# A change to a kernel

A Trainium2 kernel in raw Bass. Each change is traced through the code before it is run; then its result is given, and at the end why.

## The inputs

From the reference program:

~~~python
kernel_name = 'mk_lm_tower_d2_tok_ids2048_r4_cb4768'
~~~

The reference program's inputs, by name, type and shape:

~~~text
x: int32 [16, 128]
L0_tok_weight: float32 [32000, 512]
L0_tok_extra: float32 [4, 512]
L0_attn_ln1_g: float32 [512]
L0_attn_ln1_b: float32 [512]
L0_attn_ln2_g: float32 [512]
L0_attn_ln2_b: float32 [512]
L0_attn_wq: float32 [512, 512]
L0_attn_bq: float32 [512]
L0_attn_wkv: float32 [512, 64]
L0_attn_bkv: float32 [64]
L0_attn_wo: float32 [512, 512]
L0_attn_bo: float32 [512]
L0_attn_wfc: float32 [512, 2048]
L0_attn_bfc: float32 [2048]
L0_attn_wproj: float32 [2048, 512]
L0_attn_bproj: float32 [512]
L0_ffn_Wg: float32 [16, 512]
L0_ffn_W1: float32 [16, 352, 512]
L0_ffn_W3: float32 [16, 352, 512]
L0_ffn_W2: float32 [16, 512, 352]
L0_ffn_Ws1: float32 [704, 512]
L0_ffn_Ws3: float32 [704, 512]
L0_ffn_Ws2: float32 [512, 704]
L1_attn_Wq: bfloat16 [512, 512]
L1_attn_bq: bfloat16 [512]
L1_attn_Wk: bfloat16 [512, 512]
L1_attn_bk: bfloat16 [512]
L1_attn_Wv: bfloat16 [512, 512]
L1_attn_bv: bfloat16 [512]
L1_attn_Wo: bfloat16 [512, 512]
L1_attn_bo: bfloat16 [512]
L1_ffn_Wg1: float32 [8, 512]
L1_ffn_Wg2: float32 [8, 8]
L1_ffn_Wup: float32 [8, 256, 512]
L1_ffn_bup: float32 [8, 256]
L1_ffn_Wdown: float32 [8, 512, 256]
L1_ffn_bdown: float32 [8, 512]
~~~

## The kernel

This version passes the check below. Parts that the changes do not touch are left out, as marked.

~~~python
from contextlib import ExitStack, contextmanager
import concourse.bass as bass
from concourse import mybir
from concourse.alu_op_type import AluOpType as ALU
ACT = mybir.ActivationFunctionType
AX = mybir.AxisListType
F32 = mybir.dt.float32
F32R = mybir.dt.float32r
BF16 = mybir.dt.bfloat16
I32 = mybir.dt.int32
U32 = mybir.dt.uint32
P = 128
D = 512
KC = D // P
TILES = 16
GT = 4
GROUPS = TILES // GT
GN = GT * P
TOKENS = TILES * P
EPS = 1e-5
OVER_FIRST = 31996
HEADS, HD = 16, 32
QUADS = 4
UH = 8
UNITS = 2 * GT
ATT0_SCALE = HD ** -0.5
# ... lines 27 to 32 stand in the diff
        self.engine, self.semaphore = engine, semaphore
        self.before, self.inside, self.turns = 0, 0, 0
    def note(self, instruction):
        instruction.then_inc(self.semaphore, 1)
        self.inside += 1
    def value(self):
        return self.turns + (self.before + self.inside)
    def settle(self, passed=None):
        self.engine.wait_ge(self.semaphore, self.value())
        if passed is not None:
            self.engine.sem_inc(passed, 1)
    @contextmanager
    def loop(self, count, each):
        self.before, self.inside = self.before + self.inside, 0
        with self.engine.Fori(0, count) as i:
            self.turns = i * each
            yield i
        assert self.inside == each, (self.inside, each)
        self.before, self.inside, self.turns = self.before + count * each, 0, 0
def wait_alone(engine, semaphore, value, passed):
    engine.wait_ge(semaphore, value)
    engine.sem_inc(passed, 1)
class Norm:
    def __init__(self, k, name):
# ... lines 57 to 62 left out
        self.passed = k.sem(f"{name}_passed")
def norm_vector(v, steps, norm, turn, source, target):
    for j in range(GT):
        steps.note(v.bn_stats(norm.stats[:, j, :], source(j)))
    steps.settle(norm.passed)
    for j in range(GT):
        steps.note(v.bn_aggr(norm.mv[:, j, :], norm.stats[:, j, :]))
    steps.settle()
    v.tensor_scalar(norm.veps[:, :], norm.mv[:, :, 1], EPS, None, ALU.add).then_inc(norm.veps_ready, 1)
    v.wait_ge(norm.rstd_ready, turn + 1)
    for j in range(GT):
        last = v.tensor_scalar(target(j), source(j), norm.mv[:, j, 0:1], norm.rstd[:, j:j + 1],
                               ALU.subtract, ALU.mult)
    return last
def norm_gpsimd(pool, k, norm, turn):
    pool.wait_ge(norm.veps_ready, turn + 1)
    pool.tensor_tensor(norm.rstd[:, :], norm.veps[:, :], k.minus_half[:, :], ALU.pow)\
        .then_inc(norm.rstd_ready, 1)
class Core:
# ... lines 82 to 84 left out
    def sb(self, name, shape, dt=F32):
        return self.scope.enter_context(self.nc.sbuf_tensor(name, shape, dt))
    def ps(self, name, shape, dt=F32):
        return self.scope.enter_context(self.nc.psum_tensor(name, shape, dt))
    def sem(self, name):
        semaphore = self.nc.alloc_semaphore(name=name)
        self.semaphores.append(semaphore)
        return semaphore
# ... lines 93 to 101 left out
def row_chunks(w):
    return w.rearrange("(c p) n -> p c n", p=P)
def constants(k):
    k.ident = k.sb("ident", [P, P])
# ... lines 106 to 108 left out
    with k.nc.Block() as block:
        @block.gpsimd
        def _(pool):
            pool.memset(k.ident[:, :], 0.0).then_inc(made, 1)
# ... lines 113 to 119 left out
def attention_first(k, d):
# ... lines 121 to 125 left out
    ln_g = k.sb("ln1_g", [P, KC])
    ln_b = k.sb("ln1_b", [P, KC])
# ... lines 128 to 137 left out
    aT = k.sb("aT", [P, KC, GN])
# ... lines 139 to 150 left out
    ps_a = ps_s[:, :, :, :].rearrange("p a b c -> p (a b c)")
    ids_in = k.sem("ids_in")
    weights_in = k.sem("att0_weights_in")
# ... lines 154 to 157 left out
    x0_ready, a_ready = k.sem("x0_ready"), k.sem("a_ready")
    residual_ready = k.sem("residual_ready")
    t_ready, aT_ready = k.sem("att0_t_ready"), k.sem("aT_ready")
# ... lines 161 to 166 left out
    with k.nc.Block() as block:
        @block.sync
        def _(sp):
            sp.dma_start(ids[:, :], d["ids"]).then_inc(ids_in, 16)
            for dst, src in ((wq, row_chunks(d["wq"])), (wk4, row_chunks(d["wk4"])), (wv, row_chunks(d["wv"])),
                             (wo, row_chunks(d["wo"]))):
                sp.dma_start(dst[:, :, :], src).then_inc(weights_in, 16)
            for dst, src in ((ln_g, d["ln1_g"]), (ln_b, d["ln1_b"]), (bq, d["bq"]), (bk4, d["bk4"]),
                             (bv_rows, d["bv"].to_broadcast([P, HD])), (bo_rows, d["bo"].to_broadcast([P, D]))):
                sp.dma_start(dst[:, :], src).then_inc(weights_in, 16)
        WEIGHTS = 16 * 10
        @block.gpsimd
        def _(pool):
# ... lines 180 to 182 left out
            pool.affine_select(out=mask[:, :], in_=mask[:, :], compare_op=ALU.is_ge, fill=MASKED, base=0,
                               pattern=[[0, GN // P], [-1, P]], channel_multiplier=1).then_inc(mask_made, 1)
# ... lines 185 to 190 left out
            def group(g):
                norm_gpsimd(pool, k, norm0, g)
                norm_gpsimd(pool, k, norm1, g)
                wait_alone(pool, a_ready, g + 1, pool_passed)
                for j in range(GT):
                    t = x[:, bass.ds(g * GT + j, 1), :].rearrange("p a n -> p (a n)")
                    last = pool.tensor_tensor(t, t, bo_rows[:, :], ALU.add)
                last.then_inc(residual_ready, 1)
            pool.wait_ge(weights_in, WEIGHTS)
# ... lines 200 to 202 left out
        def _(v):
            v.sem_inc(x1_done, FIRST)
            v.sem_inc(shifted, FIRST)
            steps = Steps(v, dve)
            v.wait_ge(ids_in, 16)
            v.tensor_scalar(over[:, :], ids[:, :], OVER_FIRST, 0, ALU.subtract, ALU.max).then_inc(over_ready, 1)
# ... lines 209 to 215 left out
            def tile(buf, g, j):
                return buf[:, bass.ds(g * GT + j, 1), :].rearrange("p a n -> p (a n)")
            def normalise(g, first):
                steps.note(norm_vector(v, steps, norm0, g, lambda j: tile(h, g, j), lambda j: tile(x, g, j)))
                steps.settle(norm0.passed)
                if not first:
                    wait_alone(v, t_ready, g * KC, norm1.passed)
                norm_vector(v, steps, norm1, g, lambda j: tile(x, g, j), lambda j: a[:, j, :])\
                    .then_inc(a_ready, 1)
            def shift(g, u):
# ... lines 226 to 229 left out
                v.tensor_tensor(prob[:, u % 2, :, :], s, top[:, u % 2, :, :].to_broadcast([P, UH, P]),
                                ALU.subtract).then_inc(shifted, 1)
            def divide(g, u):
# ... lines 233 to 237 left out
                half = u % 2
# ... lines 239 to 242 left out
            def residual(g, b):
                v.wait_ge(wo_ready, g * GT + (b + 1))
                v.tensor_tensor(tile(x, g, b), ps_m[1][:, :], tile(x, g, b), ALU.add).then_inc(x1_done, 1)
            def group(g, last):
                if not last:
                    normalise(g + 1, False)
                v.wait_ge(v_mm, g + 1)
                v.tensor_tensor(vals[:, :, 0:HD], ps_m[1][:, 0:GT * HD].rearrange("p (t n) -> p t n", t=GT),
                                bv_rows[:, :].rearrange("p (t n) -> p t n", t=1).to_broadcast([P, GT, HD]),
                                ALU.add).then_inc(v_done, 1)
                v.wait_ge(residual_ready, g + 1)
                shift(g, 0)
                shift(g, 1)
                for u in range(UNITS):
                    if u + 2 < UNITS:
                        shift(g, u + 2)
                    if u % 2 == 0 and u >= 2:
                        residual(g, u // 2 - 1)
                    divide(g, u)
                residual(g, GT - 1)
            v.wait_ge(weights_in, WEIGHTS)
# ... lines 264 to 269 left out
        def _(act):
            act.sem_inc(ot_done, FIRST)
            act.wait_ge(weights_in, WEIGHTS)
            def turn(g):
                for c in range(KC):
                    act.wait_ge(t_ready, g * KC + (c + 1))
                    act.activation(aT[:, c, :], ps_a[:, c * GN:(c + 1) * GN], ACT.Identity,
                                   bias=ln_b[:, c:c + 1], scale=ln_g[:, c:c + 1]).then_inc(aT_ready, 1)
            def group(g, last):
                for c in range(KC + 1):
                    act.wait_ge(qk_mm, g * (KC + 1) + (c + 1))
                    out, bias = (qT[:, c, :], bq[:, c:c + 1]) if c < KC else (kT[:, :], bk4[:, :])
                    act.activation(out, ps_m[c % 2][:, :], ACT.Identity, bias=bias).then_inc(qk_done, 1)
# ... lines 283 to 288 left out
                def turned_heads(b):
                    act.wait_ge(ot_ready, g * GT + (b + 1))
                    act.copy(oT[:, :, :], ps_m[0][:, :].rearrange("p (c n) -> p c n", c=KC)).then_inc(ot_done, 1)
                exponent(0)
                exponent(1)
                for u in range(UNITS):
                    act.wait_ge(pt_ready, g * UNITS + (u + 1))
                    act.copy(probT[:, u % 2, :, :], ps_t[:, :, :]).then_inc(pt_done, 1)
# ... lines 297 to 306 left out
        def _(pe):
            def turn(g, first):
                pe.wait_ge(a_ready, g + 1)
                if not first:
                    pe.wait_ge(shifted, FIRST + (g - 1) * UNITS)
                for c in range(KC):
                    for j in range(GT):
                        last = pe.transpose(ps_a[:, c * GN + j * P:c * GN + (j + 1) * P],
                                            a[:, j, c * P:(c + 1) * P], k.ident[:, :])
                    last.then_inc(t_ready, 1)
            def project(g):
                pe.wait_ge(aT_ready, (g + 1) * KC)
# ... lines 319 to 366 left out
            def turn_heads(g, b):
                pe.wait_ge(o_done, g * UNITS + 2 * (b + 1))
                for c in range(KC):
                    last = pe.transpose(ps_m[0][:, c * P:(c + 1) * P], o[:, b % 2, c * P:(c + 1) * P], k.ident[:, :])
# ... lines 371 to 376 left out
            def group(g, last):
                project(g)
                if not last:
                    turn(g + 1, False)
                    pe.wait_ge(aT_ready, (g + 2) * KC)
                pe.wait_ge(qk_done, (g + 1) * (KC + 1))
                scores(g, 0)
                scores(g, 1)
                for u in range(UNITS):
                    turn_probs(g, u)
                    even = u % 2 == 0 and u >= 2
                    if even:
                        turn_heads(g, u // 2 - 1)
                    if u + 2 < UNITS:
                        scores(g, u + 2)
                    if even:
                        output(g, u // 2 - 1)
                    weigh(g, u)
                turn_heads(g, GT - 1)
                output(g, GT - 1)
            pe.wait_ge(mask_made, 3)
            pe.wait_ge(weights_in, WEIGHTS)
            turn(0, True)
# ... lines 400 to 441 stand in the diff
                    steps.note(pool.tensor_tensor(tile(h, g, j), tile(h, g, j), tile(x, g, j), ALU.add))
                steps.settle(norm.passed)
                for j in range(GT):
                    steps.note(pool.tensor_tensor(tile(h, g, j), tile(h, g, j), bproj_rows[:, :], ALU.add))
                steps.settle()
# ... lines 447 to 522 stand in the diff
        @block.sync
        def _(sp):
            sp.dma_start(d["out"].rearrange("t p n -> p t n"), k.h[:, :, :]).then_inc(out_sent, 16)
            sp.wait_ge(out_sent, 16)
BLOCK = 2 * P
E0, TOP0, SETS0, SET_TOP0 = 16, 4, 4, 2
MID0, SHARED = 352, 704
E1, TOP1, MID1 = 8, 2, 256
def chunks(n):
    return [(c, min(P, n - c)) for c in range(0, n, P)]
class Routing:
    def __init__(self, k, name, experts, top):
        self.name, self.experts, self.top = name, experts, top
        self.blocks = (TOKENS * top + experts * (BLOCK - 1)) // BLOCK
# ... lines 537 to 543 left out
        self.rows = nc.dram_tensor(f"{name}_rows", (TOKENS, D), F32).ap()
# ... lines 545 to 554 left out
        self.before = k.sb(f"{n}_before", [P, TILES, e])
# ... lines 556 to 559 left out
        self.first = k.sb(f"{n}_first", [P, 1, e])
# ... lines 561 to 592 left out
def routing_vector(v, steps, r, w, iota=True):
# ... lines 594 to 605 left out
    v.sem_inc(w.any_ready, 1)
# ... lines 607 to 612 left out
def routing_slots(v, steps, r, w, ps_rank, ps_sum):
# ... lines 614 to 631 left out
    for i in range(1, e):
        steps.settle()
        steps.note(v.tensor_tensor(w.end[:, i:i + 1], w.end[:, i - 1:i], w.blocks[:, i:i + 1], ALU.add))
    steps.settle()
    steps.note(v.tensor_tensor(w.first[:, 0, :], w.end[:, :], w.blocks[:, :], ALU.subtract))
# ... lines 637 to 639 left out
    steps.note(v.tensor_tensor(w.place[:, :, :], rank, w.before[:, :, :], ALU.add))
    steps.settle()
    steps.note(v.tensor_scalar(w.first[:, 0, :], w.first[:, 0, :], float(BLOCK), None, ALU.mult))
    steps.note(v.tensor_reduce(w.expertf[:, :], w.past[:, :, :], AX.X, ALU.add))
    steps.settle()
    steps.note(v.tensor_tensor(w.place[:, :, :], w.place[:, :, :], w.first[:, :, :].to_broadcast([P, TILES, e]),
                               ALU.add))
    steps.note(v.tensor_scalar(r.expert[:, :], w.expertf[:, :], float(e - 1), None, ALU.min))
    for c in range(r.top):
        steps.settle()
        steps.note(v.tensor_tensor(w.product[:, :, :], w.place[:, :, :], w.chosen[:, c, :, :], ALU.mult))
        steps.settle()
        steps.note(v.tensor_reduce(w.slotf[:, :, c], w.product[:, :, :], AX.X, ALU.add))
    steps.settle()
    v.tensor_copy(r.slot[:, :, :], w.slotf[:, :, :]).then_inc(w.slot_ready, 1)
def routing_scatter(pool, r, w):
    pool.wait_ge(w.map_zeroed, 16)
    pool.wait_ge(w.slot_ready, 1)
    for t in range(TILES):
        for c in range(r.top):
            pool.indirect_dma_start(r.map, bass.IndirectOffsetOnAxis(ap=r.slot[:, t, c:c + 1].bitcast(U32), axis=0),
# ... lines 661 to 667 stand in the diff
    width = 2 * mid if gated else mid
    parts = KC + nm
    turns = (nb - 1) // 2
    spare = k.x[:, :, :].rearrange("p t n -> p (t n)")
    up = [spare[:, i * KC * width:(i + 1) * KC * width].rearrange("p (c n) -> p c n", c=KC) for i in range(2)]
    down = [k.sb(f"{n}_down{i}", [P, nm, D]) for i in range(2)]
    two = lambda name, shape: [k.sb(f"{n}_{name}{part}", shape, F32R) for part in ("", "_rest")]
    up_parts = [two(f"up_part{i}", [P, KC, width]) for i in range(2)]
    down_parts = [two(f"down_part{i}", [P, nm, D]) for i in range(2)]
    if not gated:
        up_bias = [k.sb(f"{n}_up_bias{i}", [P, nm]) for i in range(2)]
        down_bias = [k.sb(f"{n}_down_bias{i}", [P, D]) for i in range(2)]
# ... lines 680 to 686 left out
    ps_t = [k.ps(f"{n}_ps_t{i}", [P, 2, BLOCK]) for i in range(2)]
    ps_u = [k.ps(f"{n}_ps_u{i}", [P, 2, BLOCK]) for i in range(3)]
    ps_d = [k.ps(f"{n}_ps_d{i}", [P, D]) for i in range(2)]
    pair = lambda s: [k.sem(f"{n}_{s}{i}") for i in range(2)]
    up_in, rows_in, y_out = pair("up_in"), pair("rows_in"), pair("y_out")
    pick_ready, cut, cut_rest = pair("pick_ready"), pair("cut"), pair("cut_rest")
    turned, down_mm, y_ready, y1_ready = pair("turned"), pair("down_mm"), pair("y_ready"), pair("y1_ready")
    rows_cut, rows_rest = k.sem(f"{n}_rows_cut"), k.sem(f"{n}_rows_rest")
    up_mm, act_done, hid_made = k.sem(f"{n}_up_mm"), k.sem(f"{n}_act_done"), k.sem(f"{n}_hid_made")
    hid_cut, hid_rest = k.sem(f"{n}_hid_cut"), k.sem(f"{n}_hid_rest")
    LOADS = 16 * (2 if gated else 4)
    def piece(q, s):
        if s < KC:
            return up[q][:, s, :], up_parts[q][0][:, s, :], up_parts[q][1][:, s, :]
        return (down[q][:, s - KC, :], down_parts[q][0][:, s - KC, :], down_parts[q][1][:, s - KC, :])
# ... lines 702 to 709 left out
    with k.nc.Block() as block:
        @block.sync
        def _(sp):
            def load(i, q, last):
                e = sp.value_load(r.expert[0:1, bass.ds(2 * i + q, 1)], min_val=0, max_val=r.experts - 1)
                sp.wait_ge(cut_rest[q], FIRST + i * parts)
# ... lines 716 to 732 left out
        def _(pool):
            def gather(i, q, last):
                wait_alone(pool, turned[q], FIRST + i, k.passed_pool)
                pool.tensor_copy(pick[q][:, :], r.token[:, bass.ds(4 * i + 2 * q, 2)]).then_inc(pick_ready[q], 1)
# ... lines 737 to 742 left out
        def _(act):
            for s in (y_ready if gated else [hid_made]) + y_out:
                act.sem_inc(s, FIRST)
            def cut_weights(i, q, some):
                for s in some:
                    if s == 0:
                        act.wait_ge(up_in[q], LOADS * (i + 1))
                        act.wait_ge(down_mm[q], FIRST + i)
                    came, part, rest = piece(q, s)
                    act.copy(part, came).then_inc(cut[q], 1)
            def cut_rows(i, q):
                act.wait_ge(turned[q], FIRST + i + 1)
                for half in range(2):
                    act.copy(rowsT[0][:, 2 * half:2 * half + 2, :], ps_t[half][:, :, :]).then_inc(rows_cut, 1)
            def hidden(i, q, m):
# ... lines 758 to 761 left out
                else:
                    act.activation(hid[0:size, m, :], ps_u[m][0:size, 0, :], ACT.Silu,
                                   bias=up_bias[q][0:size, m:m + 1]).then_inc(hid_made, 1)
            def cut_hidden(i, q, m):
                size = mids[m][1]
                act.wait_ge(hid_made, FIRST + (2 * i + q) * nm + (m + 1))
                act.copy(hidT[0][0:size, m, :], hid[0:size, m, :]).then_inc(hid_cut, 1)
            def step(i, q, last):
                then = following(i, q)
                if not last:
                    cut_weights(*then, (0,))
                for m in range(nm):
                    hidden(i, q, m)
                    if not last and m < nm - 1:
                        cut_weights(*then, (m + 1,))
                    cut_hidden(i, q, m)
                if not last:
                    cut_rows(*then)
                    cut_weights(*then, range(nm, parts))
                act.wait_ge(y_out[q], FIRST + 16 * i)
                act.wait_ge(down_mm[q], FIRST + i + 1)
                if gated:
                    act.copy(y[q][:, 0, :], ps_d[0][:, :]).then_inc(y_ready[q], 1)
                act.wait_ge(y_ready[q], FIRST + i + 1)
                act.wait_ge(y1_ready[q], FIRST + i + 1)
                act.dma_start(r.result[bass.ds((2 * i + q) * BLOCK, BLOCK), :]
                              .rearrange("(j p) n -> p j n", p=P), y[q][:, :, :]).then_inc(y_out[q], 16)
# ... lines 789 to 792 left out
        def _(v):
            for s in ([hid_made] if gated else y_ready) + y1_ready + cut_rest:
                v.sem_inc(s, FIRST)
            def rest_of_weights(i, q, some):
                for s in some:
                    came, part, rest = piece(q, s)
                    v.wait_ge(cut[q], i * parts + (s + 1))
                    v.tensor_tensor(rest, came, part, ALU.subtract).then_inc(cut_rest[q], 1)
            def rest_of_rows(i, q):
                for half in range(2):
                    two_chunks = slice(2 * half, 2 * half + 2)
                    v.wait_ge(rows_cut, 2 * (2 * i + q) + (half + 1))
                    v.tensor_tensor(rowsT[1][:, two_chunks, :], ps_t[half][:, :, :], rowsT[0][:, two_chunks, :],
                                    ALU.subtract).then_inc(rows_rest, 1)
# ... lines 807 to 811 left out
            def rest_of_hidden(i, q, m):
                size = mids[m][1]
                v.wait_ge(hid_cut, (2 * i + q) * nm + (m + 1))
                v.tensor_tensor(hidT[1][0:size, m, :], hid[0:size, m, :], hidT[0][0:size, m, :], ALU.subtract)\
                    .then_inc(hid_rest, 1)
            def step(i, q, last):
# ... lines 818 to 842 left out
        def _(pe):
            for s in down_mm + turned:
                pe.sem_inc(s, FIRST)
            def turn(i, q):
                pe.wait_ge(rows_in[q], 32 * (i + 1))
                for c in range(KC):
                    for j in range(2):
                        last = pe.transpose(ps_t[c // 2][:, c % 2, j * P:(j + 1) * P],
                                            rows[q][:, j, c * P:(c + 1) * P], k.ident[:, :])
                last.then_inc(turned[q], 1)
            def step(i, q, last):
# ... lines 854 to 856 left out
                for m, (c, size) in enumerate(mids):
                    for side in range(2 if gated else 1):
                        first = side * mid + c
                        for a in range(KC):
                            for p, (w, x) in enumerate(PASSES):
                                mm = pe.matmul(ps_u[m][0:size, side, :], up_parts[q][w][:, a, first:first + size],
# ... lines 863 to 874 left out
                for j in range(2):
                    for m, (c, size) in enumerate(mids):
                        if j == 0:
                            pe.wait_ge(hid_rest, (2 * i + q) * nm + (m + 1))
                        for p, (w, x) in enumerate(PASSES):
                            mm = pe.matmul(ps_d[j][:, :], hidT[x][0:size, m, j * P:(j + 1) * P],
# ... lines 881 to 915 left out
def mixture_first_route(k, d):
# ... lines 917 to 923 left out
    norm = Norm(k, "norm3")
    a = k.sb("m0_a", [P, GT, D])
    aT = k.x[:, :, :].rearrange("p (c g) n -> p c (g n)", c=KC)
# ... lines 927 to 939 left out
    ps_a = [k.ps(f"m0_ps_a{i}", [P, 2, GN]) for i in range(2)]
# ... lines 941 to 943 left out
    weights_in, dve = k.sem("m0_weights_in"), k.sem("m0_dve")
    a_ready, rows_out = k.sem("m0_a_ready"), k.sem("m0_rows_out")
    t_ready, aT_ready = k.sem("m0_t_ready"), k.sem("m0_aT_ready")
# ... lines 947 to 950 left out
    WEIGHTS = 16 * 4
    with k.nc.Block() as block:
# ... lines 953 to 1070 left out
        def _(pe):
# ... lines 1072 to 1092 left out
            def shared(g):
# ... lines 1094 to 1100 left out
                for j in range(GT):
                    pe.wait_ge(added, FIRST + g * GT + max(j - 1, 0))
                    for m, (c, size) in enumerate(mids):
                        if j == 0:
                            pe.wait_ge(hid_ready, FIRST + g * nm + (m + 1))
                        mm = pe.matmul(ps_d[j % 2][:, :], hidT[0:size, m, j * P:(j + 1) * P], ws2[0:size, m, :],
# ... lines 1107 to 1122 left out
def attention_second(k, d):
    h = k.h
    raw = {n: k.sb(f"raw_{n}", [P, KC, D], BF16) for n in "qkvo"}
# ... lines 1126 to 1129 left out
    norm = Norm(k, "norm4")
    a = k.sb("a2_a", [P, GT, D])
    aT, aT_rest = k.sb("a2_aT", [P, KC, GN], F32R), k.sb("a2_aT_rest", [P, KC, GN], F32R)
# ... lines 1133 to 1142 left out
    ps_a = [k.ps(f"a2_ps_a{i}", [P, GN]) for i in range(4)]
    ps_m = [k.ps(f"a2_ps_m{i}", [P, GN]) for i in range(4)]
    weights_in, cast = k.sem("a2_weights_in"), k.sem("a2_cast")
    dve = k.sem("a2_dve")
    a_ready, t_ready, aT_ready = k.sem("a2_a_ready"), k.sem("a2_t_ready"), k.sem("a2_aT_ready")
# ... lines 1148 to 1156 left out
    with k.nc.Block() as block:
# ... lines 1158 to 1164 left out
        WEIGHTS = 16 * 8
# ... lines 1166 to 1170 left out
        def _(v):
# ... lines 1172 to 1177 left out
            def normalise(g, first):
                if not first:
                    wait_alone(v, t_ready, g * KC, norm.passed)
                norm_vector(v, steps, norm, g, lambda j: tile_of(h, g, j), lambda j: a[:, j, :]).then_inc(a_ready, 1)
# ... lines 1182 to 1214 left out
            def group(g, last):
                if not last:
                    normalise(g + 1, False)
                for j in range(GT):
                    v.wait_ge(v_mm, g * GT + (j + 1))
                    v.tensor_tensor(vals[:, j, :], ps_m[j][:, :], bv16[:, :], ALU.add).then_inc(v_added, 1)
                if not last:
                    turn_rest(g + 1)
                shift(g, 0)
                shift(g, 1)
                for b in range(GT):
                    if b >= 1:
                        heads_rest(g, b - 1)
                    divide(g, b)
                    if b + 2 < GT:
                        shift(g, b + 2)
                    if b >= 1:
                        residual(g, b - 1)
                heads_rest(g, GT - 1)
                residual(g, GT - 1)
# ... lines 1235 to 1241 left out
        def _(act):
# ... lines 1243 to 1250 left out
            def turn(g):
                for c in range(KC):
                    act.wait_ge(t_ready, g * KC + (c + 1))
                    act.copy(aT[:, c, :], ps_a[c][:, :]).then_inc(aT_ready, 1)
            def group(g, last):
                for c in range(QK):
                    act.wait_ge(qk_mm, g * QK + (c + 1))
                    out, bias = (qT, bias_q) if c < KC else (kT, bias_k)
# ... lines 1259 to 1289 left out
        def _(pe):
            def turn(g, first):
                pe.wait_ge(a_ready, g + 1)
                if not first:
                    pe.wait_ge(shifted, FIRST + (g - 1) * GT)
                    pe.wait_ge(pt_done, FIRST + (g - 1) * GT)
                for c in range(KC):
                    for j in range(GT):
                        last = pe.transpose(ps_a[c][:, j * P:(j + 1) * P], a[:, j, c * P:(c + 1) * P], k.ident[:, :])
                    last.then_inc(t_ready, 1)
            def project(g):
# ... lines 1301 to 1306 left out
                for c in range(QK):
# ... lines 1308 to 1310 left out
                    for i in range(KC):
                        for part in (aT, aT_rest):
                            mm = pe.matmul(ps_m[c % 4][:, :], w[:, i, (c % KC) * P:(c % KC + 1) * P], part[:, i, :],
                                           start=(i == 0 and part is aT), stop=(i == KC - 1 and part is aT_rest))
                    mm.then_inc(qk_mm, 1)
                for j in range(GT):
                    pe.wait_ge(qk_done, g * QK + (KC + 1 + j))
                    for i in range(KC):
                        for part in (aT, aT_rest):
                            mm = pe.matmul(ps_m[j][:, :], part[:, i, j * P:(j + 1) * P], wt["v"][:, i, :],
                                           start=(i == 0 and part is aT), stop=(i == KC - 1 and part is aT_rest))
                    mm.then_inc(v_mm, 1)
            def scores(g, b):
                if b >= 2:
                    pe.wait_ge(shifted, FIRST + g * GT + (b - 1))
                for hh in range(HEADS2):
                    for c in range(HC2):
                        mm = pe.matmul(ps_a[b % 2][:, hh * P:(hh + 1) * P], qT[:, HC2 * hh + c, b * P:(b + 1) * P],
# ... lines 1329 to 1340 left out
            def weigh(g, b):
# ... lines 1342 to 1344 left out
                for hh in range(HEADS2):
                    mm = pe.matmul(ps_m[0][:, hh * HC2 * P:(hh + 1) * HC2 * P], probT[:, b % 2, hh, :],
                                   vals[:, b, hh * HC2 * P:(hh + 1) * HC2 * P], start=True, stop=True)
                mm.then_inc(pv_ready, 1)
            def output(g, b):
# ... lines 1350 to 1352 left out
                for part in (oT, oT_rest):
                    for c in range(KC):
                        mm = pe.matmul(ps_m[2][:, :], part[:, c, :], wt["o"][:, c, :],
                                       start=(c == 0 and part is oT), stop=(c == KC - 1 and part is oT_rest))
                mm.then_inc(wo_ready, 1)
            def group(g, last):
                project(g)
                if not last:
                    turn(g + 1, False)
                    pe.wait_ge(aT_rest_ready, (g + 2) * KC)
                pe.wait_ge(qk_done, (g + 1) * QK)
                scores(g, 0)
                scores(g, 1)
                for b in range(GT + 1):
                    if b < GT:
                        turn_probs(g, b)
                    if b + 2 < GT:
                        scores(g, b + 2)
                    if b >= 1:
                        turn_heads(g, b - 1)
                    if b < GT:
                        weigh(g, b)
                    if b >= 1:
                        output(g, b - 1)
# ... lines 1377 to 1381 left out
def mixture_second_route(k, d):
# ... lines 1383 to 1386 left out
    norm = Norm(k, "norm5")
    a = k.sb("m1_a", [P, GT, D])
    aT = k.sb("m1_aT", [P, KC, GN])
# ... lines 1390 to 1392 left out
    ps_a = [k.ps(f"m1_ps_a{i}", [P, GN]) for i in range(4)]
    ps_r = k.ps("m1_ps_r", [P, GN])
    ps_q = k.ps("m1_ps_q", [P, GN])
    weights_in, dve = k.sem("m1_weights_in"), k.sem("m1_dve")
    a_ready, rows_out = k.sem("m1_a_ready"), k.sem("m1_rows_out")
    t_ready, aT_ready = k.sem("m1_t_ready"), k.sem("m1_aT_ready")
    rt_mm, rt_out, r_mm, r_out = k.sem("m1_rt_mm"), k.sem("m1_rt_out"), k.sem("m1_r_mm"), k.sem("m1_r_out")
    gap_ready, exp_ready = k.sem("m1_gap_ready"), k.sem("m1_exp_ready")
    with k.nc.Block() as block:
        @block.sync
        def _(sp):
            sp.sem_inc(rows_out, FIRST)
            sp.dma_start(wg1[:, :, :], row_chunks(d["wg1"])).then_inc(weights_in, 16)
            sp.dma_start(wg2[:, :], d["wg2"]).then_inc(weights_in, 16)
            with sp.Fori(0, GROUPS) as g:
                sp.wait_ge(a_ready, g + 1)
# ... lines 1409 to 1418 left out
        def _(v):
            steps = Steps(v, dve)
            with steps.loop(GROUPS, 2 * GT) as g:
                wait_alone(v, t_ready, FIRST + g * KC, norm.passed)
                wait_alone(v, rows_out, FIRST + 16 * g, norm.passed)
                norm_vector(v, steps, norm, g, lambda j: tile_of(h, g, j), lambda j: a[:, j, :])\
                    .then_inc(a_ready, 1)
# ... lines 1426 to 1431 left out
            v.tensor_tensor(gap[:, :, :], r.best[:, :, 1:2], r.best[:, :, 0:1], ALU.subtract).then_inc(gap_ready, 1)
# ... lines 1433 to 1447 left out
        def _(act):
            act.sem_inc(aT_ready, FIRST)
            act.sem_inc(r_out, FIRST)
            with act.Fori(0, GROUPS) as g:
                for c in range(KC):
                    act.wait_ge(t_ready, FIRST + g * KC + (c + 1))
                    act.copy(aT[:, c, :], ps_a[c][:, :]).then_inc(aT_ready, 1)
# ... lines 1455 to 1462 left out
        def _(pe):
            pe.sem_inc(t_ready, FIRST)
            pe.wait_ge(weights_in, 32)
            with pe.Fori(0, GROUPS) as g:
                pe.wait_ge(a_ready, g + 1)
                pe.wait_ge(aT_ready, FIRST + g * KC)
                for c in range(KC):
                    for j in range(GT):
                        last = pe.transpose(ps_a[c][:, j * P:(j + 1) * P], a[:, j, c * P:(c + 1) * P], k.ident[:, :])
                    last.then_inc(t_ready, 1)
                wait_alone(pe, aT_ready, FIRST + (g + 1) * KC, k.passed_pe)
                for c in range(KC):
                    mm = pe.matmul(ps_r[0:E1, :], wg1[:, c, :], aT[:, c, :], start=(c == 0), stop=(c == KC - 1))
                mm.then_inc(rt_mm, 1)
                wait_alone(pe, rt_out, g + 1, k.passed_pe)
                wait_alone(pe, r_out, FIRST + g, k.passed_pe)
                for j in range(GT):
                    mm = pe.matmul(ps_q[:, j * E1:(j + 1) * E1], tanhT[:, j * P:(j + 1) * P], wg2[:, :],
                                   start=True, stop=True)
                mm.then_inc(r_mm, 1)
# ... lines 1483 to 1491 left out
def program(nc, d, stages=9):
    with ExitStack() as whole:
# ... lines 1494 to 1501 left out
        for n, stage in enumerate(STAGES):
# ... lines 1503 to 1507 left out
          attention_second, mixture_second_route, mixture_second_experts, mixture_second_combine]
def columns(a):
    import numpy as np
    return np.ascontiguousarray(np.reshape(a, (-1, P)).T)
def layouts(inputs):
    import numpy as np
    i = {n: np.asarray(a) for n, a in inputs.items()}
    wkv, bkv = i["L0_attn_wkv"], i["L0_attn_bkv"]
    a = {
        "ids": columns(i["x"].reshape(-1)), "tok": i["L0_tok_weight"], "extra": i["L0_tok_extra"],
        "wq": i["L0_attn_wq"], "wk4": np.tile(wkv[:, :HD], (1, QUADS)), "wv": wkv[:, HD:], "wo": i["L0_attn_wo"],
        "ln1_g": columns(i["L0_attn_ln1_g"]), "ln1_b": columns(i["L0_attn_ln1_b"]),
# ... lines 1520 to 1526 stand in the diff
        e, m, _ = w.shape
        return w.transpose(0, 2, 1).reshape(e, KC, P, m).transpose(0, 2, 1, 3)
    def downs(w):
        e, o, m = w.shape
        pad = -m % P
        w = np.concatenate([w.transpose(0, 2, 1), np.zeros((e, pad, o), w.dtype)], 1)
        return w.reshape(e, -1, P, o).transpose(0, 2, 1, 3).reshape(e, P, -1)
    a |= {
        "wg": i["L0_ffn_Wg"].T, "ws1": i["L0_ffn_Ws1"].T, "ws3": i["L0_ffn_Ws3"].T, "ws2": i["L0_ffn_Ws2"].T,
        "m0_up": np.concatenate([ups(i["L0_ffn_W1"]), ups(i["L0_ffn_W3"])], 3).reshape(E0, P, -1),
        "m0_down": downs(i["L0_ffn_W2"]),
    }
    for n in "qkvo":
        a["w2" + n] = i["L1_attn_W" + n].T
    a |= {
        "b2q": columns(i["L1_attn_bq"]), "b2k": columns(i["L1_attn_bk"]),
        "b2v": i["L1_attn_bv"].reshape(1, D), "b2o": i["L1_attn_bo"].reshape(1, D),
        "wg1": i["L1_ffn_Wg1"].T, "wg2": i["L1_ffn_Wg2"].T,
        "m1_up": ups(i["L1_ffn_Wup"]).reshape(E1, P, -1), "m1_down": downs(i["L1_ffn_Wdown"]),
        "m1_up_bias": i["L1_ffn_bup"].reshape(E1, -1, P).transpose(0, 2, 1), "m1_down_bias": i["L1_ffn_bdown"],
    }
    return {n: np.ascontiguousarray(b) for n, b in a.items()}
# ... lines 1549 to 1559 left out
~~~

## The check

Each version is built for the chip and then run in the instruction-level simulator with its race detector on. The run must end, and the outputs must be finite and agree with the reference within bounds. A version can fail by a data race, a semaphore race, a deadlock, NaN or inf, wrong values, a read of memory that it has not written, or a refusal by the build. The simulator fills memory that was never written with NaN and refuses most reads of bytes that still belong to an earlier tile. The race detector takes semaphore waits and drains, with what follows from them, as order. Queue order serves between TensorE's matmuls and transposes, except in the row-tile case below; on another engine it does not order a compute instruction's write after an earlier compute instruction's read, whatever the distance. It also counts as data races, when nothing orders them, two engines on one PSUM bank and 32-partition quadrant, reads included; two matmuls from different row tiles of one tiling mode into one bank and quadrant; and two Pool instructions in which different Q7 cores both read or both write the same 16 partitions, the cores being counted from each operand's start partition. A wait on an engine's compute instruction covers its earlier compute instructions. Most reads of SBUF or PSUM bytes last written under another tensor's name are refused, padding included.

## Change 1, to the kernel above

~~~diff
--- before.py
+++ after.py
@@ -27,6 +27,8 @@
 MASKED = -1e30
 INTER = 2048
 IC = INTER // P
+SC = 2
+SLICES = IC // SC
 FIRST = 1
 class Steps:
     def __init__(self, engine, semaphore):
@@ -400,42 +402,73 @@
             with pe.Fori(0, GROUPS - 1) as g:
                 group(g, False)
             group(GROUPS - 1, True)
+PASSES = ((0, 0), (0, 1), (1, 0))
 def feed_forward(k, d):
     h, x = k.h, k.x
-    wfc = k.sb("wfc", [P, KC, INTER])
-    wproj = k.sb("wproj", [P, IC, D])
+    half = SC * P * KC
+    raw = [k.sb(f"ff_raw{i}", [P, 2 * half]) for i in range(2)]
+    parts = [[k.sb(f"ff_part{i}{part}", [P, 2 * half], F32R) for part in ("", "_rest")] for i in range(2)]
     ln_g = k.sb("ln2_g", [P, KC])
     ln_b = k.sb("ln2_b", [P, KC])
     bfc = k.sb("bfc", [P, IC])
     bproj_rows = k.sb("bproj_rows", [P, D])
     norm = Norm(k, "norm2")
     a = k.sb("ff_a", [P, GT, D])
-    aT = k.sb("ff_aT", [P, KC, GN])
-    gT = k.sb("gT", [P, IC, GN])
-    ps_a = [k.ps(f"ff_ps_a{c}", [P, GN]) for c in range(KC)]
-    ps_f = [k.ps(f"ps_f{i}", [P, GN]) for i in range(2)]
+    aT = [k.sb(f"ff_aT{part}", [P, KC, TOKENS], F32R) for part in ("", "_rest")]
+    gT = [[k.sb(f"gT{i}{part}", [P, SC, GN], F32R) for part in ("", "_rest")] for i in range(2)]
+    bias = [k.sb(f"ff_bias{i}", [P, SC]) for i in range(2)]
+    ps_a = [k.ps(f"ff_ps_a{c}", [P, GN]) for c in range(2)]
+    ps_f = [[k.ps(f"ps_f{i}{c}", [P, GN]) for c in range(SC)] for i in range(2)]
     ps_p = [k.ps(f"ps_p{i}", [P, D]) for i in range(2)]
-    weights_in, proj_in = k.sem("ff_weights_in"), k.sem("proj_in")
+    consts_in, raw_in = k.sem("ff_consts_in"), [k.sem(f"ff_raw_in{i}") for i in range(2)]
     dve = k.sem("ff_dve")
-    a_ready, t_ready, aT_ready = k.sem("ff_a_ready"), k.sem("ff_t_ready"), k.sem("ff_aT_ready")
-    fc_mm, gelu_done = k.sem("fc_mm"), k.sem("gelu_done")
+    a_ready, t_ready = k.sem("ff_a_ready"), k.sem("ff_t_ready")
+    aT_made, aT_cut, aT_rest = k.sem("ff_aT_made"), k.sem("ff_aT_cut"), k.sem("ff_aT_rest")
+    cut, cut_rest, bias_ready = k.sem("ff_cut"), k.sem("ff_cut_rest"), k.sem("ff_bias_ready")
+    fc_mm, gelu_done, hid_cut, hid_rest = k.sem("fc_mm"), k.sem("gelu_done"), k.sem("ff_hid_cut"), k.sem("ff_hid_rest")
     proj_mm, h_done = k.sem("proj_mm"), k.sem("ff_h_done")
     pool_own, summed = k.sem("ff_pool"), k.sem("ff_summed")
+    CONSTS = 16 * 4
+    WAVE = 2 * GROUPS
+    CUT_AT = 1
+    def fc_weights(q, w, i, c):
+        first = i * SC * P + c * P
+        return parts[q][w][:, first:first + P]
+    def proj_weights(q, w, c):
+        return parts[q][w][:, half + c * D:half + (c + 1) * D]
+    def waves(engine, step):
+        for m in range(CUT_AT + GROUPS):
+            step(0, m, True)
+        with engine.Fori(1, SLICES // 2) as i:
+            for m in range(CUT_AT - GROUPS, CUT_AT + GROUPS):
+                step(i, m, False)
+        for m in range(CUT_AT - GROUPS, 0):
+            step(SLICES // 2, m, False)
+    def cuts(i, m):
+        if m == CUT_AT:
+            return 2 * i + 1, 1
+        if m == CUT_AT - GROUPS and not isinstance(i, int):
+            return 2 * i, 0
+        return None
+    def tile(buf, g, j):
+        return buf[:, bass.ds(g * GT + j, 1), :].rearrange("p a n -> p (a n)")
     with k.nc.Block() as block:
         @block.sync
         def _(sp):
             for dst, src in ((ln_g, d["ln2_g"]), (ln_b, d["ln2_b"]), (bfc, d["bfc"]),
                              (bproj_rows, d["bproj"].to_broadcast([P, D]))):
-                sp.dma_start(dst[:, :], src).then_inc(weights_in, 16)
-            sp.dma_start(wfc[:, :, :], row_chunks(d["wfc"])).then_inc(weights_in, 16)
-            sp.dma_start(wproj[:, :, :], row_chunks(d["wproj"])).then_inc(proj_in, 16)
-        WEIGHTS = 16 * 5
-        def tile(buf, g, j):
-            return buf[:, bass.ds(g * GT + j, 1), :].rearrange("p a n -> p (a n)")
+                sp.dma_start(dst[:, :], src).then_inc(consts_in, 16)
+            for i in range(2):
+                sp.dma_start(raw[i][:, :], d["ff"][i, :, :]).then_inc(raw_in[i], 16)
+            with sp.Fori(1, SLICES // 2) as i:
+                for q in range(2):
+                    sp.wait_ge(cut_rest, 4 * i - 2 + 2 * q)
+                    sp.dma_start(raw[q][:, :], d["ff"][bass.ds(2 * i + q, 1), :, :].rearrange("a p n -> (a p) n"))\
+                        .then_inc(raw_in[q], 16)
         @block.gpsimd
         def _(pool):
             steps = Steps(pool, pool_own)
-            pool.wait_ge(weights_in, WEIGHTS)
+            pool.wait_ge(consts_in, CONSTS)
             with steps.loop(GROUPS, 2 * GT) as g:
                 norm_gpsimd(pool, k, norm, g)
                 for j in range(GT):
@@ -447,76 +480,143 @@
                 pool.sem_inc(summed, 1)
         @block.vector
         def _(v):
-            v.sem_inc(h_done, FIRST)
             steps = Steps(v, dve)
-            def normalise(g, first):
-                if not first:
-                    wait_alone(v, t_ready, g * KC, norm.passed)
-                norm_vector(v, steps, norm, g, lambda j: tile(x, g, j), lambda j: a[:, j, :]).then_inc(a_ready, 1)
-            def group(g, last):
-                if not last:
-                    normalise(g + 1, False)
-                v.wait_ge(summed, g + 1)
+            def normalise(g):
+                if g > 0:
+                    v.wait_ge(t_ready, g * KC)
+                norm_vector(v, steps, norm, g, lambda j: x[:, g * GT + j, :], lambda j: a[:, j, :])\
+                    .then_inc(a_ready, 1)
+            def rest_of_turned(g, some):
+                for c in some:
+                    v.wait_ge(aT_cut, g * KC + (c + 1))
+                    v.tensor_tensor(aT[1][:, c, g * GN:(g + 1) * GN], ps_a[c % 2][:, :],
+                                    aT[0][:, c, g * GN:(g + 1) * GN], ALU.subtract).then_inc(aT_rest, 1)
+            def rest_of_weights(e, q):
+                for s in range(2):
+                    v.wait_ge(cut, 2 * e + (s + 1))
+                    at = slice(s * half, (s + 1) * half)
+                    v.tensor_tensor(parts[q][1][:, at], raw[q][:, at], parts[q][0][:, at], ALU.subtract)\
+                        .then_inc(cut_rest, 1)
+            def rest_of_hidden(n, m):
+                for c in range(SC):
+                    v.wait_ge(hid_cut, n * SC + (c + 1))
+                    v.tensor_tensor(gT[m % 2][1][:, c, :], ps_f[m % 2][c][:, :], gT[m % 2][0][:, c, :],
+                                    ALU.subtract).then_inc(hid_rest, 1)
+            def accumulate(n, m):
                 for j in range(GT):
-                    v.wait_ge(proj_mm, g * GT + (j + 1))
-                    v.tensor_tensor(tile(h, g, j), ps_p[j % 2][:, :], tile(h, g, j), ALU.add).then_inc(h_done, 1)
-            normalise(0, True)
-            with steps.loop(GROUPS - 1, 2 * GT) as g:
-                group(g, False)
-            group(GROUPS - 1, True)
+                    v.wait_ge(proj_mm, n * GT + (j + 1))
+                    t = h[:, (m % GROUPS) * GT + j, :]
+                    v.tensor_tensor(t, ps_p[j % 2][:, :], t, ALU.add).then_inc(h_done, 1)
+            def step(i, m, first):
+                n = i * WAVE + m
+                prepare = first and m < GROUPS - 1
+                if prepare:
+                    normalise(m + 1)
+                rest_of_hidden(n, m)
+                if prepare:
+                    rest_of_turned(m + 1, (0, 1))
+                if not first or m > 0:
+                    if first and m <= GROUPS:
+                        v.wait_ge(summed, m)
+                    accumulate(n - 1, m - 1)
+                if prepare:
+                    rest_of_turned(m + 1, (2, 3))
+                if cuts(i, m):
+                    rest_of_weights(*cuts(i, m))
+            normalise(0)
+            rest_of_weights(0, 0)
+            rest_of_turned(0, range(KC))
+            waves(v, step)
+            accumulate(SLICES * GROUPS - 1, -1)
         @block.scalar
         def _(act):
-            def turn(g):
+            def turned(g):
                 for c in range(KC):
                     act.wait_ge(t_ready, g * KC + (c + 1))
-                    act.activation(aT[:, c, :], ps_a[c][:, :], ACT.Identity, bias=ln_b[:, c:c + 1],
-                                   scale=ln_g[:, c:c + 1]).then_inc(aT_ready, 1)
-            def group(g, last):
-                for c in range(IC):
-                    act.wait_ge(fc_mm, g * IC + (c + 1))
-                    act.activation(gT[:, c, :], ps_f[c % 2][:, :], ACT.Gelu_apprx_tanh, bias=bfc[:, c:c + 1])\
+                    act.activation(ps_a[c % 2][:, :], ps_a[c % 2][:, :], ACT.Identity, bias=ln_b[:, c:c + 1],
+                                   scale=ln_g[:, c:c + 1]).then_inc(aT_made, 1)
+                    act.wait_ge(aT_made, g * KC + (c + 1))
+                    act.copy(aT[0][:, c, g * GN:(g + 1) * GN], ps_a[c % 2][:, :]).then_inc(aT_cut, 1)
+            def cut_weights(e, q, i, first):
+                act.wait_ge(raw_in[q], 16 * (i + 1))
+                if not first:
+                    act.wait_ge(proj_mm, (e - 1) * GROUPS * GT)
+                for s in range(2):
+                    at = slice(s * half, (s + 1) * half)
+                    act.copy(parts[q][0][:, at], raw[q][:, at]).then_inc(cut, 1)
+                act.copy(bias[q][:, :], bfc[:, bass.ds(e * SC, SC)]).then_inc(bias_ready, 1)
+            def step(i, m, first):
+                n = i * WAVE + m
+                if m % GROUPS == 0:
+                    act.wait_ge(bias_ready, 2 * i + m // GROUPS + 1)
+                if not first or m >= 2:
+                    act.wait_ge(proj_mm, (n - 1) * GT)
+                for c in range(SC):
+                    f = ps_f[m % 2][c][:, :]
+                    act.wait_ge(fc_mm, n * SC + (c + 1))
+                    act.activation(f, f, ACT.Gelu_apprx_tanh, bias=bias[m // GROUPS % 2][:, c:c + 1])\
                         .then_inc(gelu_done, 1)
-                if not last:
-                    turn(g + 1)
-            act.wait_ge(weights_in, WEIGHTS)
-            turn(0)
-            with act.Fori(0, GROUPS - 1) as g:
-                group(g, False)
-            group(GROUPS - 1, True)
+                    act.wait_ge(gelu_done, n * SC + (c + 1))
+                    act.copy(gT[m % 2][0][:, c, :], f).then_inc(hid_cut, 1)
+                if first and m < GROUPS - 1:
+                    turned(m + 1)
+                if cuts(i, m):
+                    cut_weights(*cuts(i, m), i, first)
+            act.wait_ge(consts_in, CONSTS)
+            cut_weights(0, 0, 0, True)
+            turned(0)
+            waves(act, step)
         @block.tensor
         def _(pe):
-            def turn(g):
-                pe.wait_ge(a_ready, g + 1)
-                pe.wait_ge(aT_ready, g * KC)
-                for c in range(KC):
+            def turn(g, some):
+                for c in some:
+                    if g * KC + c >= 2:
+                        pe.wait_ge(aT_rest, g * KC + c - 1)
                     for j in range(GT):
-                        last = pe.transpose(ps_a[c][:, j * P:(j + 1) * P], a[:, j, c * P:(c + 1) * P], k.ident[:, :])
+                        last = pe.transpose(ps_a[c % 2][:, j * P:(j + 1) * P], a[:, j, c * P:(c + 1) * P],
+                                            k.ident[:, :])
                     last.then_inc(t_ready, 1)
-            def group(g, last):
-                pe.wait_ge(aT_ready, (g + 1) * KC)
-                for c in range(IC):
-                    if c >= 2:
-                        pe.wait_ge(gelu_done, g * IC + (c - 1))
-                    for i in range(KC):
-                        mm = pe.matmul(ps_f[c % 2][:, :], wfc[:, i, c * P:(c + 1) * P], aT[:, i, :],
-                                       start=(i == 0), stop=(i == KC - 1))
+            def up(i, m, first):
+                n, g, q = i * WAVE + m, m % GROUPS, m // GROUPS % 2
+                if first and m < GROUPS:
+                    pe.wait_ge(aT_rest, (m + 1) * KC)
+                if g == 0:
+                    pe.wait_ge(cut_rest, 2 * (2 * i + m // GROUPS) + 2)
+                if not first or m >= 2:
+                    pe.wait_ge(hid_rest, (n - 1) * SC)
+                for c in range(SC):
+                    for a_ in range(KC):
+                        for p, (w, t) in enumerate(PASSES):
+                            mm = pe.matmul(ps_f[m % 2][c][:, :], fc_weights(q, w, a_, c),
+                                           aT[t][:, a_, g * GN:(g + 1) * GN], start=(a_ == 0 and p == 0),
+                                           stop=(a_ == KC - 1 and p == len(PASSES) - 1))
                     mm.then_inc(fc_mm, 1)
-                if not last:
-                    turn(g + 1)
+            def down(n, m):
+                q = m // GROUPS % 2
+                pe.wait_ge(hid_rest, (n + 1) * SC)
                 for j in range(GT):
-                    pe.wait_ge(h_done, FIRST + g * GT + max(j - 1, 0))
-                    for c in range(IC):
-                        if j == 0:
-                            pe.wait_ge(gelu_done, g * IC + (c + 1))
-                        mm = pe.matmul(ps_p[j % 2][:, :], gT[:, c, j * P:(j + 1) * P], wproj[:, c, :],
-                                       start=(c == 0), stop=(c == IC - 1))
+                    if not isinstance(n, int) or n * GT + j - 1 > 0:
+                        pe.wait_ge(h_done, n * GT + j - 1)
+                    for c in range(SC):
+                        for p, (t, w) in enumerate(PASSES):
+                            mm = pe.matmul(ps_p[j % 2][:, :], gT[m % 2][t][:, c, j * P:(j + 1) * P],
+                                           proj_weights(q, w, c), start=(c == 0 and p == 0),
+                                           stop=(c == SC - 1 and p == len(PASSES) - 1))
                     mm.then_inc(proj_mm, 1)
-            pe.wait_ge(weights_in, WEIGHTS)
-            turn(0)
-            pe.wait_ge(proj_in, 16)
-            with pe.Fori(0, GROUPS - 1) as g:
-                group(g, False)
-            group(GROUPS - 1, True)
+            def step(i, m, first):
+                up(i, m, first)
+                prepare = first and m < GROUPS - 1
+                if prepare:
+                    pe.wait_ge(a_ready, m + 2)
+                    turn(m + 1, (0, 1))
+                if not first or m > 0:
+                    down(i * WAVE + m - 1, m - 1)
+                if prepare:
+                    turn(m + 1, (2, 3))
+            pe.wait_ge(a_ready, 1)
+            turn(0, range(KC))
+            waves(pe, step)
+            down(SLICES * GROUPS - 1, -1)
 def write_output(k, d):
     out_sent = k.sem("out_sent")
     with k.nc.Block() as block:
@@ -661,7 +761,6 @@
                                     w.token_id[:, t:t + 1], None).then_inc(w.scattered, 16)
     pool.wait_ge(w.scattered, 16 * TILES * r.top)
     pool.dma_start(w.map[:, :], r.map.rearrange("(a b) n -> a (b n)", b=P)).then_inc(w.map_in, 16)
-PASSES = ((0, 0), (0, 1), (1, 0))
 def experts(k, d, r, mid, gated):
     n, nb, mids = r.name + "e", r.blocks, chunks(mid)
     nm = len(mids)
@@ -1520,7 +1619,11 @@
         "ln2_g": columns(i["L0_attn_ln2_g"]), "ln2_b": columns(i["L0_attn_ln2_b"]),
         "bq": columns(i["L0_attn_bq"]), "bk4": np.tile(bkv[:HD], QUADS).reshape(P, 1),
         "bv": bkv[HD:].reshape(1, HD), "bo": i["L0_attn_bo"].reshape(1, D),
-        "wfc": i["L0_attn_wfc"], "bfc": columns(i["L0_attn_bfc"]), "wproj": i["L0_attn_wproj"],
+        "ff": np.concatenate([i["L0_attn_wfc"].reshape(KC, P, SLICES, SC * P).transpose(2, 1, 0, 3)
+                              .reshape(SLICES, P, -1),
+                              i["L0_attn_wproj"].reshape(SLICES, SC, P, D).transpose(0, 2, 1, 3)
+                              .reshape(SLICES, P, -1)], 2),
+        "bfc": columns(i["L0_attn_bfc"]),
         "bproj": i["L0_attn_bproj"].reshape(1, D),
     }
     def ups(w):
~~~

### Trace

1. The diff, hunk by hunk.
 - Constants: `SC = 2`, `SLICES = 8`. `PASSES` moves up to sit before `feed_forward`.
 - Allocations: `raw` ×2, `parts` 2×2 (F32R), `aT` ×2 at [P, 4, 2048], `gT` 2×2, `bias` ×2. PSUM is now `ps_a` ×2, `ps_f` 2×2, `ps_p` ×2.
 - Semaphores: `consts_in`, `raw_in`, `aT_made/cut/rest`, `cut`, `cut_rest`, `bias_ready`, `hid_cut`, `hid_rest`.
 - `waves`, `cuts`, `tile`: the new schedule.
 - SP: streams `d["ff"]` slices into `raw[q]`.
 - GpSimd: only the name of the constants wait changes.
 - VectorE, ScalarE, TensorE: bodies rewritten. `h_done` loses its FIRST increment, and one `wait_alone` becomes `wait_ge`.
 - Experts: the old `PASSES` line goes. `layouts`: `ff` replaces `wfc` and `wproj`.

2. Space. With `half` = 2·128·4 = 1024, `raw` is 16384 bytes per partition, `parts` 32768, `aT` 65536, `gT` 16384, `a` 8192, `bproj_rows` 2048. `h` and `x` are 65536, and the identity is 512. These come to 207360. `ln2`, `bfc`, `bias` and the norm tensors add about 300, giving roughly 207660. The Trainium skill's SBUF page gives about 208 KiB usable, 212992, which leaves some 5.3 KB. Other persistent tensors of `Core` are left out, so the fit is likely but not provable here. PSUM: 2 + 4 + 2 = 8 banks of 2 KiB, exactly full.

3. Layout. `wfc.reshape(KC,P,SLICES,SC*P).transpose(2,1,0,3)` puts chunk a_, column c·128 at a_·256 + c·128. `first = i * SC * P + c * P` reads the same place. `wproj` becomes [slice, P, SC, D], read at `half + c*D`. Both halves are 1024 wide. The indices agree.

4. Does the schedule cover each item once? First part: m = 0..4, n = 0..4. Loop i = 1, 2, 3 with m = -3..4: n = 5..12, 13..20, 21..28. Tail i = 4, m = -3..-1: n = 29..31. That is 32 = 8·4. For m = -3, `m // GROUPS % 2` = 1 (slice 2i-1 is odd), `m % 2` = 1 (n = 5 is odd), `m % GROUPS` = 1 (5 % 4). The final `down(31, -1)` picks q = 1, gT[1]; `accumulate(31, -1)` picks group 3. All right.

5. Weights. `cuts` gives slice 1 at n = 1, slice 2 at n = 5, slice 3 at n = 9, slice 7 at n = 25, and none in the integer tail. Can slice 2 overwrite `parts[0]` while slice 0 is being read? `act.wait_ge(proj_mm, (e - 1) * GROUPS * GT)` is 16, so downs 0..3 are done, and the earlier ups with them. That down runs in PE step 4, so no cycle arises. Slice 3 waits for 32, downs 0..7, last issued in PE step 8. VectorE writes the rest part only after `cut`, which follows that wait. PE at n = 8 waits `cut_rest` ≥ 2·2+2 = 6, slice 2 complete.

6. `raw`. SP waits `4*i - 2 + 2*q`: for i = 1, 2 then 4; for i = 2, 6 then 8. Value 2 means VectorE finished slice 0, and each of its reads came after ScalarE's `cut`. Both readers are covered. ScalarE waits `raw_in[q]` ≥ 16(i+1): 16 for slices 0 and 1, 32 for 2 and 3, 64 for 6 and 7. Each slot has its own semaphore with one DMA in flight at a time, as the skill's DMA page requires.

7. `bias[0]` is rewritten at n = 5 by the engine whose Gelu read it at n = 3. Same-engine order does not cover a write after a read, but `act.wait_ge(gelu_done, n * SC + (c + 1))` had passed for n = 3. The new value is read after `bias_ready` ≥ 2i + m//4 + 1: 1, 2, 3, 4 at n = 0, 4, 8, 12. `bass.ds(e * SC, SC)` ends at column 16 for e = 7.

8. Transposes, chunk N = 4g + c in bank N % 2. PE waits `aT_rest` ≥ N-1, that is, chunk N-2 finished by VectorE. ScalarE rewrites the bank in place after `t_ready`, waits `aT_made`, copies, and increments `aT_cut`; VectorE then reads. Could ScalarE touch the bank VectorE is reading? Its next chunk is in the other bank, and the one after needs a `t_ready` that itself waited on `aT_rest`. Each bank has one engine at a time. The subtract has one PSUM input, which is legal.

9. Hidden. `up(n)` waits `hid_rest` ≥ 2(n-1), items through n-2, before reusing `ps_f[m % 2]`. ScalarE waits `proj_mm` ≥ 4(n-1), downs through n-2, before rewriting `gT[m % 2]`; VectorE's rest write follows `hid_cut`. Gelu in place and the copy are separated by `gelu_done`. `down(n)` waits `hid_rest` ≥ 2(n+1). Starts are skipped only for n < 2.

10. Is the dropped FIRST on `h_done` missed? Item K = 4n+j waits `h_done` ≥ K-1, so item K-2 is done; K = 0 and 1 need nothing, and n is an int there. Bank K % 2 is free. VectorE re-adds to the same `h` tile 16 items later: its `proj_mm` wait implies PE's `h_done` wait, which covers the earlier write. GpSimd's sums are covered by `v.wait_ge(summed, m)` for m = 1..4, before groups 0..3.

11. Norm. `wait_alone` is replaced by `v.wait_ge(t_ready, g * KC)` with a fixed value. It still shows that turn(g-1) finished, hence that the previous reads of `norm.mv` and `norm.rstd` and PE's reads of `a` ended. The extra `passed` increment is lost; no printed line waits on it. Whether the builder objects to a constant wait directly before `bn_stats` is not shown. The four normalisations occur at start and m = 0, 1, 2, matching GpSimd's four turns.

12. Deadlock at m = 1. PE: up(1), turn(2, 0–1), down(0), turn(2, 2–3). VectorE: normalise(2) needs `t_ready` 8, from PE step 0; then hidden 1, turned 0–1, accumulate(0), turned 2–3, weights of slice 1. `down(0)` at j = 2 needs `h_done` 1, which follows turned 0–1, already transposed and cut by ScalarE after Gelu 1. ScalarE then waits for chunks 2 and 3, which follow down(0). Nothing loops. Start: turn(0) chunk 2 needs `aT_rest` 1; VectorE reaches it after `rest_of_weights(0, 0)`, which ScalarE feeds first. Tail: PE ends with down(31) and VectorE consumes it.

13. Operands. Both matmul operands are F32R, each output is one bank of 512 fp32, and `start` appears once per bank group. The three passes hi·hi, hi·lo, lo·hi match those of the experts, so only lo·lo is dropped.

14. Weighing. No ordering gap was found. The riskiest new access is the overwrite of `parts[q]` while PE uses the other slot, closed by `act.wait_ge(proj_mm, (e - 1) * GROUPS * GT)`. What remains is SBUF room hidden in left-out lines and the bare wait before `bn_stats`. The forecast is a pass.

Verdict before the run: it passes the check (chance of passing: 86 in 100).

### Result

The version passed the check.

## Why change 1 passed

A near version read memory that it had not written, or went out of bounds:

~~~text
RuntimeError: Attempt to read data for sbuf tensor bfc (id: 61) accessed memory that's potentially conflicting with
  - kT (line 88, 
~~~

From that version to this one:

~~~diff
--- before.py
+++ after.py
@@ -456,9 +456,9 @@
         @block.sync
         def _(sp):
-            for i in range(2):
-                sp.dma_start(raw[i][:, :], d["ff"][i, :, :]).then_inc(raw_in[i], 16)
             for dst, src in ((ln_g, d["ln2_g"]), (ln_b, d["ln2_b"]), (bfc, d["bfc"]),
                              (bproj_rows, d["bproj"].to_broadcast([P, D]))):
                 sp.dma_start(dst[:, :], src).then_inc(consts_in, 16)
+            for i in range(2):
+                sp.dma_start(raw[i][:, :], d["ff"][i, :, :]).then_inc(raw_in[i], 16)
             with sp.Fori(1, SLICES // 2) as i:
                 for q in range(2):
@@ -563,6 +563,6 @@
                 if cuts(i, m):
                     cut_weights(*cuts(i, m), i, first)
+            act.wait_ge(consts_in, CONSTS)
             cut_weights(0, 0, 0, True)
-            act.wait_ge(consts_in, CONSTS)
             turned(0)
             waves(act, step)
~~~

The easiest place to break is the first read of `bfc`. `cut_weights(0, 0, 0, True)` ends with `act.copy(bias[q][:, :], bfc[:, bass.ds(e * SC, SC)])`, and inside it only `act.wait_ge(raw_in[q], 16 * (i + 1))` waits for a DMA. That semaphore is raised by the load of `raw[0]`, not by that of `bfc`. The line that covers `bfc` is `act.wait_ge(consts_in, CONSTS)`, which now stands before the call. `CONSTS` is 16 · 4 = 64, all four constant loads complete.

The near version had that wait after `cut_weights` and issued the two `raw` loads first. ScalarE could then pass `raw_in` and copy `bfc` before its load had landed. Its message names `bfc` as the tensor read and `kT`, a tensor of `attention_first`, as the conflicting memory: the bytes still belonged to the earlier tensor. The message as shown prints no instruction, but that copy is the only line of `feed_forward` that reads `bfc`, and its later calls come after the wait on `consts_in`, so the first call is the one that failed.

Both the load order and the wait changed. The wait gives an order by itself. No run of the old wait with the new load order is shown. The rule on stale bytes comes from the stated check and the message.

On a chip. No chip run of this version is shown, and a pass in the simulator leaves that open.

The trace in hindsight. The forecast was right, but its reasons miss the place that broke in the near version. Step 7 follows `bias` and its source range ("ends at column 16 for e = 7") yet no step asks what orders the first read of `bfc` after its DMA. Step 6 covers `raw_in` only, and step 14 names `parts[q]` as the riskiest access. One line of step 1 is false: on GpSimd not only the name of the constants wait changes, since its value falls from 80 (`16 * 5`, with the `wfc` load) to 64 (`CONSTS`); this does no harm. Step 2 rested on left-out tensors of `Core`, and step 11 left open the builder's view of a plain wait before `bn_stats`; the result settles both, since the version built and ran.

To carry over. When a change splits weight loads and constant loads onto separate semaphores, list every tensor the first helper call reads, small bias copies included, and find before each read a wait that covers that tensor's load. DMA issue order alone does not stand in for such a wait.
